# A change to a kernel

A Trainium2 kernel in raw Bass for eight cores. Each change is traced through the code before it is run; then its result is given, and at the end why.

## The inputs

From the reference program:

~~~python
kernel_name = 'mk_seq_preln_d1_jaxref_1024_888129'
def setup_inputs(seed: int = 0):
    np.random.seed(seed)
    _w = jnp.asarray
    def _L0_attn_setup():
        import jax, jax.numpy as jnp
        import numpy as np
        B, N, DIM = (2, 4096, 1024)
        H, DH, F = (16, 64, 256)
        key = jax.random.key(seed)
        ks = jax.random.split(key, 12)
        s = 1.0 / np.sqrt(DIM)
        inp = {'x': jax.random.normal(ks[0], (B, N, DIM), jnp.float32), 'Wq': jax.random.normal(ks[1], (DIM, H * DH), jnp.float32) * s, 'bq': jax.random.normal(ks[2], (H * DH,), jnp.float32) * 0.02, 'Wk': jax.random.normal(ks[3], (DIM, H * DH), jnp.float32) * s, 'bk': jax.random.normal(ks[4], (H * DH,), jnp.float32) * 0.02, 'Wv': jax.random.normal(ks[5], (DIM, H * DH), jnp.float32) * s, 'bv': jax.random.normal(ks[6], (H * DH,), jnp.float32) * 0.02, 'Wproj': jax.random.normal(ks[7], (H * DH, DIM), jnp.float32) * s, 'bproj': jax.random.normal(ks[8], (DIM,), jnp.float32) * 0.02, 'wq_feat': jax.random.normal(ks[9], (DH, F), jnp.float32) / np.sqrt(DH), 'wk_feat': jax.random.normal(ks[10], (DH, F), jnp.float32) / np.sqrt(DH)}
        return inp
    _L0_attn_in = _L0_attn_setup()
    def _L0_ffn_setup():
        import jax, jax.numpy as jnp
        import numpy as np
        D_MODEL = 1024
        D_FF = 4096
        NUM_EXPERTS = 8
        B, N = (16, 1024)
        key = jax.random.key(seed)
        ks = jax.random.split(key, 7)
        s_in = 1.0 / np.sqrt(D_MODEL)
        s_ff = 1.0 / np.sqrt(D_FF)
        return {'x': jax.random.normal(ks[0], (B, N, D_MODEL), dtype=jnp.float32), 'Wr': jax.random.uniform(ks[1], (D_MODEL, NUM_EXPERTS), jnp.float32, -s_in, s_in), 'br': jax.random.uniform(ks[2], (NUM_EXPERTS,), jnp.float32, -s_in, s_in), 'W1': jax.random.uniform(ks[3], (NUM_EXPERTS, D_MODEL, D_FF), jnp.float32, -s_in, s_in), 'b1': jax.random.uniform(ks[4], (NUM_EXPERTS, D_FF), jnp.float32, -s_in, s_in), 'W2': jax.random.uniform(ks[5], (NUM_EXPERTS, D_FF, D_MODEL), jnp.float32, -s_ff, s_ff), 'b2': jax.random.uniform(ks[6], (NUM_EXPERTS, D_MODEL), jnp.float32, -s_ff, s_ff)}
    _L0_ffn_in = _L0_ffn_setup()
    _d = {
        "L0_attn_x": _L0_attn_in["x"],
        "L0_attn_Wq": _L0_attn_in["Wq"],
        "L0_attn_bq": _L0_attn_in["bq"],
        "L0_attn_Wk": _L0_attn_in["Wk"],
        "L0_attn_bk": _L0_attn_in["bk"],
        "L0_attn_Wv": _L0_attn_in["Wv"],
        "L0_attn_bv": _L0_attn_in["bv"],
        "L0_attn_Wproj": _L0_attn_in["Wproj"],
        "L0_attn_bproj": _L0_attn_in["bproj"],
        "L0_attn_wq_feat": _L0_attn_in["wq_feat"],
        "L0_attn_wk_feat": _L0_attn_in["wk_feat"],
        "L0_ffn_Wr": _L0_ffn_in["Wr"],
        "L0_ffn_br": _L0_ffn_in["br"],
        "L0_ffn_W1": _L0_ffn_in["W1"],
        "L0_ffn_b1": _L0_ffn_in["b1"],
        "L0_ffn_W2": _L0_ffn_in["W2"],
        "L0_ffn_b2": _L0_ffn_in["b2"],
    }
    _x0 = _d["L0_attn_x"]
    _d["L0_attn_x"] = jax.random.normal(jax.random.fold_in(jax.random.key(seed), 1), (8, 8192, 1024), dtype=_x0.dtype)
    del _x0
    return _d
~~~

## The kernel

This version passes the check below. Parts that the changes do not touch are left out, as marked.

~~~python
import contextlib
import numpy as np
import ml_dtypes
import concourse.bass as bass
import concourse.mybir as mybir
from concourse.bass_utils import run_bass_kernel_spmd
F32 = mybir.dt.float32
BF16 = mybir.dt.bfloat16
I32 = mybir.dt.int32
AF = mybir.ActivationFunctionType
ALU = mybir.AluOpType
AXX = mybir.AxisListType.X
N_CORES = 8
SEQ = 8192
D = 1024
H = 16
FD = 256
DFF = 4096
NEXP = 8
TG = 512
NG = SEQ // TG
NSUB = SEQ // 128
NU = 8 * NG
# ... lines 24 to 32 stand in the diff
SMALL0 = 16512
MAIN0 = 20352
MAIN_END = MAIN0 + 204 * KB
W1_BLOCKS = [(0, 1), (1, 3), (3, 6), (6, 12), (12, 20), (20, 32)]
W2_BLOCKS = [(0, 8), (8, 18), (18, 25), (25, 32)]
F1_ORDER = [(t, fc) for f0, f1e in W1_BLOCKS for t in range(3) for fc in range(f0, f1e)]
F1_ORDER += [(t, fc) for t in range(3, NCT) for fc in range(32)]
F1_POS = {tf: i for i, tf in enumerate(F1_ORDER)}
F1_DONE = [max(F1_POS[(t, fc)] for fc in range(32)) + 1 for t in range(NCT)]
def build_program():
    nc = bass.Bass("TRN2", target_bir_lowering=False)
    x_d = nc.dram_tensor("x", [SEQ, D], F32, kind="ExternalInput")
    wq_d = nc.dram_tensor("wq", [2, 128, 8, 512], F32, kind="ExternalInput")
    wk_d = nc.dram_tensor("wk", [2, 128, 8, 512], F32, kind="ExternalInput")
    wv_d = nc.dram_tensor("wv", [2, 128, 8, 512], F32, kind="ExternalInput")
    wp_d = nc.dram_tensor("wp", [2, 128, 8, 512], F32, kind="ExternalInput")
    bc_d = nc.dram_tensor("bcols", [128, 16], F32, kind="ExternalInput")
    bvr_d = nc.dram_tensor("bvrep", [128, D], F32, kind="ExternalInput")
    bpr_d = nc.dram_tensor("bprep", [128, D], F32, kind="ExternalInput")
    wqf_d = nc.dram_tensor("wqf", [128, FD], F32, kind="ExternalInput")
    wkf_d = nc.dram_tensor("wkf", [128, FD], F32, kind="ExternalInput")
    wr_d = nc.dram_tensor("wr", [128, 512], F32, kind="ExternalInput")
    rc_d = nc.dram_tensor("rconst", [128, 24], F32, kind="ExternalInput")
    w1_d = nc.dram_tensor("w1", [NEXP * 32, 128, D], F32, kind="ExternalInput")
    b1_d = nc.dram_tensor("b1", [NEXP * 128, 32], F32, kind="ExternalInput")
# ... lines 58 to 64 stand in the diff
    y_scr = nc.dram_tensor("yscr", [SEQ, D], BF16, kind="Internal")
    ctx = contextlib.ExitStack()
    def at(name, shape, dt, off):
        return nc.alloc_sbuf_tensor_at(name, shape, dt, offset=off)
    small_at = [SMALL0]
    def small(name, shape, dt):
        n = 4 * int(np.prod(shape[1:]))
        t = at(name, shape, dt, small_at[0])
        small_at[0] += (n + 31) // 32 * 32
        assert small_at[0] <= MAIN0
        return t
    def main(name, shape, dt, kb):
        return at(name, shape, dt, MAIN0 + int(kb * KB))
# ... lines 78 to 87 stand in the diff
    cand = small("cand", [128, 8], F32)
    cand2 = small("cand2", [128, 8], F32)
    smax = small("smax", [128, 1], F32)
    eseli = small("eseli", [128, 1], I32)
    b1selT = small("b1selT", [128, 32], F32)
    bcols = small("bcols_s", [128, 16], F32)
    bkc, bqc = bcols[:, 0:8], bcols[:, 8:16]
    warm = small("warm", [128, 1], F32)
    bst = small("bst", [128, 48], F32)
    mv = [small(f"mv{i}", [128, 8], F32) for i in range(2)]
    lnv = [small(f"lnv{i}", [128, 4], F32) for i in range(2)]
    rstd = [small(f"rstd{i}", [128, 4], F32) for i in range(2)]
    bsty = small("bsty", [128, 48], F32)
    mvy = small("mvy", [128, 8], F32)
    lnvy = small("lnvy", [128, 4], F32)
    rstdy = small("rstdy", [128, 4], F32)
    nmy = small("nmy", [128, 4], F32)
    nmry = small("nmry", [128, 4], F32)
    wk = main("wk_s", [128, 2, 8, 512], BF16, 0)
    wv = main("wv_s", [128, 2, 8, 512], BF16, 16)
    wq = main("wq_s", [128, 2, 8, 512], BF16, 32)
    wp = main("wp_s", [128, 2, 8, 512], BF16, 48)
    xnT = [main(f"xnT{i}", [128, 8, TG], BF16, 64 + 8 * i) for i in range(2)]
# ... lines 111 to 122 stand in the diff
    wr = main("wr_s", [128, 512], F32, 120)
    qp = [main(f"qp{i}", [128, 2048], BF16, 128.25 + 4 * i) for i in range(RING)]
    y = [main(f"y{i}", [128, D], BF16, 172.25 + 2 * i) for i in range(8)]
    b0 = 188.25
# ... lines 127 to 138 stand in the diff
    b2rep = main("b2rep", [128, D], F32, 88)
    w2a = main("w2a", [128, 18, D], BF16, 92)
    w2b = main("w2b", [128, 14, D], BF16, 176)
    w2 = [w2a[:, i, :] for i in range(18)] + [w2b[:, i, :] for i in range(14)]
    hb = [main(f"hb{i}", [128, 32, TC], BF16, 128 + 16 * i) for i in range(3)]
# ... lines 144 to 157 stand in the diff
    s_const = sem("s_const")
    s_wkf = sem("s_wkf")
    s_wqf = sem("s_wqf")
# ... lines 161 to 164 left out
    s_ms = sem("s_memset")
    s_d = sem("s_dve_chain")
    s_xa = [sem(f"s_xa{i}") for i in range(8)]
    s_va = sem("s_va")
    s_ln = sem("s_ln")
# ... lines 170 to 177 left out
    s_vmm = sem("s_vmm")
    s_vev = sem("s_vev")
    s_kf = sem("s_kf")
# ... lines 181 to 202 stand in the diff
    s_x1 = sem("s_x1")
    s_x1st = [sem(f"s_x1st{i}") for i in range(8)]
    s_vy = sem("s_vy")
    s_rstdy = sem("s_rstdy")
# ... lines 207 to 212 stand in the diff
    s_rdve = sem("s_router_dve")
    s_rpe = sem("s_router_pe")
    s_gb1 = sem("s_gb1")
# ... lines 216 to 219 left out
    s_x1c = [sem(f"s_x1c{i}") for i in range(3)]
    s_f1 = sem("s_f1")
    s_hev = sem("s_hev")
# ... lines 223 to 229 stand in the diff
        elif n < Y_ACT[0]:
            eng.wait_ge(s_yd, n + 1)
        else:
            eng.wait_ge(s_yd, n + 1 - len(Y_ACT))
    def sp_prog(sp):
# ... lines 235 to 239 left out
        def load_xn(g):
            sp.wait_ge(s_xst[g % 2], 16 * (NG // 2))
            if g < 2:
                sp.wait_ge(s_vmm, 8 * (NG - 1 + g))
            else:
                sp.wait_ge(s_qmm, 8 * (g - 1))
            sp.dma_start(out=xnT[g % 2][:, :, :], in_=xn_scr[g]).then_inc(s_xnl[g % 2], 16)
        sp.dma_start(out=eye[:, :], in_=eye_d[:, :]).then_inc(s_eye, 16)
        for n in range(4):
            load_xa(n)
        sp.dma_start(out=bcols[:, :], in_=bc_d[:, :]).then_inc(s_bc, 16)
        sp.wait_ge(s_wk[0], 16)
        sp.dma_start(out=bvrep[:, :], in_=bvr_d[:, :]).then_inc(s_bv, 16)
        for n in range(4, 8):
            load_xa(n)
        sp.wait_ge(s_wv[1], 16)
# ... lines 256 to 262 stand in the diff
                for s in range(4):
                    load_xa(4 * (g + 2) + s)
            if g < 2:
# ... lines 266 to 279 left out
        for u in range(NSLOT + 1):
            if u % 8 == 1 and 2 <= (u + 15) // 8 < NG:
                load_xn((u + 15) // 8)
# ... lines 283 to 295 stand in the diff
                sp.dma_start(out=x1_scr[n * 128:(n + 1) * 128, :], in_=xb[n % 8][:, :]
                             ).then_inc(s_x1st[n % 8], 16)
            w = u - LAG_P - 6
            if w >= 0 and w % 4 < 2 and w // 4 < NSUB // 2:
                n = 2 * (w // 4) + w % 4
                wait_y(sp, n)
# ... lines 302 to 314 stand in the diff
        for t in range(NCT):
            if t + 3 < NCT:
                sp.wait_ge(s_f1, F1_DONE[t])
                load_yt(sp, t + 3)
            for n in (2 * t, 2 * t + 1):
# ... lines 320 to 322 left out
                if n + 3 < NSUB:
                    sp.wait_ge(s_ost[n % 3], 16 * (n // 3 + 1))
                    load_x1(sp, n + 3)
        for i in range(3):
            sp.wait_ge(s_ost[i], 16 * len(range(i, NSUB, 3)))
    def load_yt(sp, t):
        for n in (2 * t, 2 * t + 1):
            sp.wait_ge(s_yst[n % 8], 16 * (n // 8 + 1))
        sp.dma_start_transpose(out=ytc[t % 3][:, :, :], in_=y_scr[t * TC:(t + 1) * TC, :]
                               ).then_inc(s_ytc[t % 3], 16)
    def load_x1(sp, n):
        sp.wait_ge(s_x1st[n % 8], 16 * (n // 8 + 1))
        sp.dma_start(out=x1c[n % 3][:, :], in_=x1_scr[n * 128:(n + 1) * 128, :]
                     ).then_inc(s_x1c[n % 3], 16)
    def act_prog(act):
# ... lines 338 to 351 left out
        def rstd_y(j):
            s = 2 * (j % 2)
            rstd_of(s_vy, 2 * (j + 1), mvy[:, 2 * s + 1:2 * s + 4:2], lnvy[:, s:s + 2],
                    rstdy[:, s:s + 2], s_rstdy)
        def apply_y(n):
            s = n % 4
            c = 2 * (n - Y_ACT[0])
            act.activation(nmy[:, s:s + 1], mvy[:, 2 * s:2 * s + 1], AF.Copy, bias=0.0,
                           scale=-1.0).then_inc(s_nmr, 1)
            act.wait_ge(s_rstdy, n // 2 + 1)
            act.wait_ge(s_nmr, c + 1)
# ... lines 363 to 388 stand in the diff
            act.activation(xnT[g][:, 4 * half:4 * half + 4, s * 128:(s + 1) * 128],
                           PTb[n % 4][:, 0:512].rearrange("p (c t) -> p c t", t=128),
                           AF.Copy).then_inc(s_tev, 1)
        def k_ev(g, p):
            act.wait_ge(s_kmm, 8 * g + p + 1)
            act.activation(kT[:, p, :], PKV[p % 2] if g == 0 else PK[:, :], AF.Identity, bias=bkc[:, p:p + 1], scale=1.0
                           ).then_inc(s_kev, 1)
        def k_exp(g, p):
            n = 8 * g + p
            for par in range(2):
                act.wait_ge(s_kf, 2 * n + par + 1)
                if par == 0 and n >= 2:
                    act.wait_ge(s_ctx, n - 1)
# ... lines 402 to 408 stand in the diff
            if fc == 0 and u >= RING:
                act.wait_ge(s_n, u - RING + 1)
            act.activation(qp[u % RING][:, fc * 1024:(fc + 1) * 1024], PF[fc][:, :], AF.Exp
                           ).then_inc(s_qexp, 1)
        act.wait_ge(s_ms, 1)
# ... lines 414 to 427 left out
        for g in range(NG):
            for p in range(8):
# ... lines 430 to 432 left out
                if g + 1 < NG:
                    k_ev(g + 1, p)
                elif p >= 1:
                    if p == 1:
                        act.wait_ge(s_const, 16 * N_CONST)
                    q_ev(p - 1)
                if p == 4 and g + 3 < NG:
                    rstd_a(g + 3)
        for u in range(NSLOT + 1):
            if u + LAG_Q < NU:
                q_ev(u + LAG_Q)
# ... lines 444 to 453 stand in the diff
                for n in (w // 2, w // 2 + 1):
                    if n in Y_ACT:
                        apply_y(n)
        act.wait_ge(s_gb1, 16)
        for n, (t, fc) in enumerate(F1_ORDER):
            act.wait_ge(s_f1, n + 1)
            act.activation(hb[t % 3][:, fc, :], P1[n % 4], AF.Relu, bias=b1selT[:, fc:fc + 1],
                           scale=1.0).then_inc(s_hev, 1)
    def dve_prog(dve):
        n_d = [0]
        def mark(ins):
            n_d[0] += 1
            ins.then_inc(s_d, 1)
            return n_d[0]
        def stats_a(g, s):
# ... lines 469 to 472 left out
            c = mark(dve.bn_stats(bst[:, b + 6:b + 12], xa[n % 8][:, 512:1024]))
            dve.wait_ge(s_d, c)
# ... lines 475 to 477 left out
        def apply_a(g, s):
# ... lines 479 to 481 left out
            elif s == 0:
                dve.wait_ge(s_rstd, g + 4)
            if g in (2, 3):
                dve.wait_ge(s_tp, 8 * (g - 2) + 2 * s + 2)
            elif g >= 4 and s == 0:
                dve.wait_ge(s_xtr[g % 2], 64 * (g // 2 - 1))
# ... lines 488 to 500 stand in the diff
                dve.wait_ge(s_bv, 16)
            dve.wait_ge(s_vmm, 8 * g + p + 1)
            dve.tensor_tensor(v[g % 2][:, s, half * 8:half * 8 + 8, 0:64],
                              (PKV[p % 2] if g == 0 else PV[:, :])
# ... lines 505 to 547 stand in the diff
            b = 12 * s
            dve.wait_ge(s_x1, w + 1)
            c = mark(dve.bn_stats(bsty[:, b + 6 * half:b + 6 * half + 6],
# ... lines 551 to 556 stand in the diff
        def apply_y(n):
# ... lines 558 to 573 stand in the diff
            apply_a(0, s - 1)
        apply_a(0, 3)
# ... lines 576 to 583 left out
        for g in range(NG):
            for p in range(8):
                if p > 0:
                    c_acc(g, p - 1)
                elif g > 0:
                    c_acc(g - 1, 7)
                if g + 1 < NG:
# ... lines 591 to 593 left out
                if g + 3 < NG:
                    if p < 4:
# ... lines 596 to 630 stand in the diff
                          ).then_inc(s_rdve, 1)
        dve.wait_ge(s_rpe, 1)
        c = mark(dve.scalar_tensor_tensor(score[:, :], PK[:, 0:8], 1.0 / SEQ, rc[:, 0:8],
                                          ALU.mult, ALU.add))
        dve.wait_ge(s_d, c)
        c = mark(dve.reduce_max(smax[:, :], score[:, :], axis=AXX))
        dve.wait_ge(s_d, c)
        c = mark(dve.tensor_scalar(cand[:, :], score[:, :], smax[:, :], -8.0, ALU.is_ge,
                                   ALU.mult))
        dve.wait_ge(s_d, c)
        c = mark(dve.tensor_tensor(cand2[:, :], cand[:, :], rc[:, 8:16], ALU.add))
        dve.wait_ge(s_d, c)
        dve.tensor_reduce(eseli[:, :], cand2[:, :], AXX, ALU.min).then_inc(s_rdve, 1)
        dve.wait_ge(s_gb2, 16)
        for n in range(NSUB):
            xt = x1c[n % 3]
            dve.wait_ge(s_x1c[n % 3], 16 * (n // 3 + 1))
            c = mark(dve.tensor_tensor(xt[:, :], xt[:, :], b2rep[:, :], ALU.add))
            dve.wait_ge(s_d, c)
            for half in range(2):
                dve.wait_ge(s_f2, 2 * n + half + 1)
                dst = xt[:, half * 512:half * 512 + 512]
                dve.tensor_tensor(dst, P2[2 * (n % 2) + half], dst, ALU.add).then_inc(s_oc, 1)
    def pe_prog(pe):
        def t_a(g, p):
            n, s, half = 8 * g + p, p // 2, p % 2
            if half == 0:
# ... lines 658 to 660 left out
            for c in range(4):
                c0 = (4 * half + c) * 128
                i_t = pe.transpose(PTb[n % 4][:, c * 128:(c + 1) * 128],
                                   xn[g % 2][:, s, c0:c0 + 128], eye[:, :])
            i_t.then_inc(s_tp, 1)
        def k_proj(g, p):
            if p == 0 and g < 2:
                pe.wait_ge(s_tev, 8 * (g + 1))
            elif p == 0:
# ... lines 670 to 673 left out
            elif g == 1 and p == 0:
                pe.wait_ge(s_vev, 8)
# ... lines 676 to 679 left out
            for dc in range(8):
                i_k = pe.matmul(PKV[p % 2] if g == 0 else PK[:, :],
                                wk[:, p // 4, dc, (p % 4) * 128:(p % 4) * 128 + 128],
                                xnT[g % 2][:, dc, :], start=(dc == 0), stop=(dc == 7))
            i_k.then_inc(s_kmm, 1)
        def v_proj(g, p):
            s, half = p % 4, p // 4
            if g == 0 and s == 0:
                pe.wait_ge(s_wv[half], 16)
            if g == 0 and p < 2:
                pe.wait_ge(s_kev, 7 + p)
            elif g == 0:
                pe.wait_ge(s_vev, p - 1)
            else:
                pe.wait_ge(s_vev, 8 * g + p)
            for dc in range(8):
                i_v = pe.matmul(PKV[p % 2] if g == 0 else PV[:, :], xnT[g % 2][:, dc, s * 128:(s + 1) * 128],
                                wv[:, half, dc, :],
                                start=(dc == 0), stop=(dc == 7))
            i_v.then_inc(s_vmm, 1)
        def k_feat(g, p):
# ... lines 701 to 704 left out
            for s in range(4):
                for par in range(2):
                    i_f = pe.matmul(PF[par][:, s * 256:(s + 1) * 256],
                                    kT[64 * par:64 * par + 64, p, s * 128:(s + 1) * 128],
                                    wkf[64 * par:64 * par + 64, :], start=True, stop=True)
                    if s == 3:
                        i_f.then_inc(s_kf, 1)
        def k_ctx(g, p):
            n = 8 * g + p
            pe.wait_ge(s_kexp, 2 * n + 2)
            if p == 0:
# ... lines 716 to 755 stand in the diff
            pe.wait_ge(s_qev, u + 1)
            for fc in range(2):
                if u >= 1:
                    pe.wait_ge(s_qexp, 2 * u - 1 + fc)
                elif fc == 0:
                    pe.wait_ge(s_kexp, 2 * NU)
                for par in range(2):
                    i_f = pe.matmul(PF[fc][:, par * 512:(par + 1) * 512],
                                    wqf[64 * par:64 * par + 64, fc * 128:(fc + 1) * 128],
# ... lines 765 to 832 stand in the diff
        for p in range(8):
            k_proj(0, p)
# ... lines 835 to 840 left out
        pe.wait_ge(s_ms, 3)
        for g in range(NG):
            for p in range(8):
                k_feat(g, p)
                if g + 1 < NG:
                    k_proj(g + 1, p)
                elif p >= 1:
                    q_proj(p - 1)
                if p > 0:
                    k_ctx(g, p - 1)
                elif g > 0:
# ... lines 852 to 861 stand in the diff
                num(u - LAG_N)
            if 0 <= u - LAG_P < NU:
                proj(u - LAG_P)
            if u + LAG_Q < NU:
# ... lines 866 to 881 stand in the diff
        def f1(t, fc):
            n = F1_POS[(t, fc)]
            if n >= 4:
                pe.wait_ge(s_hev, n - 3)
            for dc in range(8):
                i_f = pe.matmul(P1[n % 4], w1[:, fc, dc, :],
                                ytc[t % 3][:, dc, :], start=(dc == 0), stop=(dc == 7))
            i_f.then_inc(s_f1, 1)
        def f2(t, k, fc0, fc1):
            st, half = k // 2, k % 2
            for fc in range(fc0, fc1):
                i_f = pe.matmul(P2[k], hb[t % 3][:, fc, st * 128:(st + 1) * 128],
                                w2[fc][:, half * 512:half * 512 + 512],
                                start=(fc == 0), stop=(fc == 31))
            if fc1 == 32:
                i_f.then_inc(s_f2, 1)
        for b, (f0, f1e) in enumerate(W1_BLOCKS):
            pe.wait_ge(s_gw1[b], 16)
            for t in range(3):
                if b == 0:
                    pe.wait_ge(s_ytc[t], 16)
                for fc in range(f0, f1e):
                    f1(t, fc)
        for t in range(NCT):
            pe.wait_ge(s_hev, F1_DONE[t])
            if t == 0:
                for q, (f0, f1e) in enumerate(W2_BLOCKS):
                    pe.wait_ge(s_gw2[q], 16)
                    for k in range(4):
                        f2(0, k, f0, f1e)
# ... lines 912 to 915 left out
            if t + 3 < NCT:
                pe.wait_ge(s_ytc[t % 3], 16 * ((t + 3) // 3 + 1))
# ... lines 918 to 923 stand in the diff
        pool.dma_start(out=wkf[:, :], in_=wkf_d[:, :]).then_inc(s_wkf, 16)
        for i in range(2):
# ... lines 926 to 928 left out
        pool.dma_start(out=wq[:, :, :, :], in_=wq_d.rearrange("i p d c -> p i d c")).then_inc(s_wq, 16)
        pool.wait_ge(s_kmm, 48)
# ... lines 931 to 942 stand in the diff
            pool.dma_start(out=w1[:, f0:f1e, :, :],
                           in_=w1_d[bass.ds(e * 32 + f0, f1e - f0), :, :]
# ... lines 945 to 949 left out
        for i in range(8):
            pool.wait_ge(s_x1st[i], 16 * (NSUB // 8))
# ... lines 952 to 954 left out
        for i in range(8):
            pool.wait_ge(s_yst[i], 16 * (NSUB // 8))
        w2_src = w2_d.rearrange("(k p) c -> p k c", p=128)
        for q, (f0, f1e) in enumerate(W2_BLOCKS):
            dst = w2a[:, f0:f1e, :] if f1e <= 18 else w2b[:, f0 - 18:f1e - 18, :]
            pool.dma_start(out=dst, in_=w2_src[:, bass.ds(e * 32 + f0, f1e - f0), :]
# ... lines 961 to 967 left out
    ctx.close()
# ... lines 969 to 974 left out
def _stage_inputs(L0_attn_x, L0_attn_Wq, L0_attn_bq, L0_attn_Wk, L0_attn_bk, L0_attn_Wv,
# ... lines 976 to 978 left out
    f32 = np.float32
    def c(a):
        return np.ascontiguousarray(np.asarray(a, dtype=f32))
    def rows(a):
        return np.ascontiguousarray(np.broadcast_to(c(a).reshape(1, -1), (128, a.size)))
    x = c(L0_attn_x)
# ... lines 985 to 1001 stand in the diff
        "wq": halves(L0_attn_Wq), "wk": halves(L0_attn_Wk), "wv": halves(L0_attn_Wv),
        "wp": halves(L0_attn_Wproj), "bcols": np.ascontiguousarray(np.concatenate(
            [c(L0_attn_bk).reshape(8, 128).T, c(L0_attn_bq).reshape(8, 128).T], axis=1)),
        "bvrep": rows(L0_attn_bv), "bprep": rows(L0_attn_bproj),
        "wqf": wqf, "wkf": wkf, "wr": wr, "rconst": rconst,
        "w1": np.ascontiguousarray(c(L0_ffn_W1).reshape(NEXP, 8, 128, 32, 128)
                                   .transpose(0, 3, 2, 1, 4)).reshape(NEXP * 32, 128, D),
        "b1": np.ascontiguousarray(c(L0_ffn_b1).reshape(NEXP, 32, 128).transpose(0, 2, 1)
# ... lines 1010 to 1016 stand in the diff
        m = dict(common)
        m["x"] = np.ascontiguousarray(x[core])
        in_maps.append(m)
    return in_maps
def kernel(**inputs):
# ... lines 1022 to 1024 left out
    out = np.stack([np.asarray(r["out"], dtype=np.float32) for r in res.results], axis=0)
    return out
~~~

## The check

Each version is built for the chip and then run in the instruction-level simulator with its race detector on. The run must end, and the outputs must be finite and agree with the reference within bounds. A version can fail by a data race, a semaphore race, a deadlock, NaN or inf, wrong values, a read of memory that it has not written, or a refusal by the build. The simulator fills memory that was never written with NaN and refuses most reads of bytes that still belong to an earlier tile.

## Change 1, to the kernel above

~~~diff
--- before.py
+++ after.py
@@ -24,9 +24,9 @@
 TC = 256
 NCT = SEQ // TC
 LAG_Q = 7
-LAG_N = 10
-LAG_P = 18
-RING = 11
+LAG_N = 2
+LAG_P = 12
+RING = 4
 NSLOT = NU + LAG_P + 8
 Y_ACT = range(52, 63)
 KB = 1024
@@ -58,7 +58,6 @@
     w2_d = nc.dram_tensor("w2", [NEXP * DFF, D], F32, kind="ExternalInput")
     b2_d = nc.dram_tensor("b2", [NEXP, D], F32, kind="ExternalInput")
     eye_d = nc.dram_tensor("eyebf", [128, 128], BF16, kind="ExternalInput")
-    eyef_d = nc.dram_tensor("eyef", [128, 128], F32, kind="ExternalInput")
     out_d = nc.dram_tensor("out", [SEQ, D], F32, kind="ExternalOutput")
     x1_scr = nc.dram_tensor("x1scr", [SEQ, D], F32, kind="Internal")
     xn_scr = nc.dram_tensor("xnscr", [NG, 128, 8, TG], BF16, kind="Internal")
@@ -78,10 +77,12 @@
     def sem(name):
         return ctx.enter_context(nc.semaphore(name))
     epscol = small("epscol", [128, 1], F32)
-    eyef = small("eyef_s", [128, 128], F32)
     ones128 = small("ones128", [128, 128], F32)
     part = small("part", [128, 1], F32)
-    ones32 = small("ones32", [128, 32], BF16)
+    self32 = small("self32", [128, 136], F32)
+    selb = small("selb", [128, 136], BF16)
+    dsm = small("dsm", [128, 8], F32)
+    rec = small("rec", [128, 8], F32)
     rc = small("rconst_s", [128, 24], F32)
     rsum = small("rsum", [128, 8], F32)
     score = small("score", [128, 8], F32)
@@ -111,12 +112,12 @@
     kT = main("kT", [128, 8, TG], BF16, 80)
     v = [main(f"v{i}", [128, 4, H, 65], BF16, 88 + 8.125 * i) for i in range(2)]
     kp = [main(f"kp{i}", [128, 2, 1024], BF16, 104.25 + 4 * i) for i in range(2)]
-    ctxacc = main("ctxacc", [65, H * FD], F32, 112.25)
+    ctxacc = main("ctxacc", [128, 32, 65], F32, 112.25)
     xa = [main(f"xa{i}", [128, D], F32, 128.25 + 4 * i) for i in range(8)]
     xn = [main(f"xn{i}", [128, 4, D], BF16, 160.25 + 8 * i) for i in range(2)]
     bvrep = main("bvrep_s", [128, D], F32, 176.25)
-    drow = [main(f"drow{i}", [128, 4 * TG], F32, 8 * i) for i in range(2)]
-    dinvb = [main(f"dinvb{i}", [128, TG], F32, 122 + 2 * i) for i in range(3)]
+    attk = [main(f"attk{i}", [128, 4, D], BF16, 8 * i) for i in range(2)]
+    yacc = main("yacc", [128, D], F32, 122)
     attT = [main(f"attT{i}", [128, 8, TG], BF16, 16 + 8 * i) for i in range(2)]
     qT = main("qT", [128, 8, TG], BF16, 80)
     xb = [main(f"xb{i}", [128, D], F32, 88 + 4 * i) for i in range(8)]
@@ -127,12 +128,9 @@
     eye = main("eye", [128, 128], BF16, b0)
     wqf = main("wqf_s", [128, FD], BF16, b0 + 0.25)
     wkf = main("wkf_s", [128, FD], BF16, b0 + 0.75)
-    ctxT = main("ctxT", [128, 32, 64], BF16, b0 + 1.25)
-    ks = main("ks", [128, 32, 32], BF16, b0 + 5.25)
+    ctxT = main("ctxT", [128, 32, 65], BF16, b0 + 1.25)
     bprep = main("bprep_s", [128, D], F32, b0 + 7.25)
     dsb = main("dsb", [128, TG], F32, b0 + 11.25)
-    dre = main("dre", [64, 64], F32, b0 + 13.25)
-    drr = main("drr", [64, 64], F32, b0 + 13.5)
     w1 = main("w1_s", [128, 32, 8, 128], BF16, 0)
     ytc = [main(f"ytc{i}", [128, 8, TC], BF16, 64 + 4 * i) for i in range(3)]
     x1c = [main(f"x1c{i}", [128, D], F32, 76 + 4 * i) for i in range(3)]
@@ -144,14 +142,14 @@
     PF = [ctx.enter_context(nc.psum_tensor(f"pf{i}", [128, 1024], F32)) for i in range(2)]
     PK = ctx.enter_context(nc.psum_tensor("pk", [128, 512], F32))
     PV = ctx.enter_context(nc.psum_tensor("pv", [128, 512], F32))
-    PC = ctx.enter_context(nc.psum_tensor("pc", [128, 512], F32))
-    PT = ctx.enter_context(nc.psum_tensor("pt", [128, 512], F32))
-    PTb = [b.bitcast(BF16) for b in (PT[:, :], PC[:, :], PF[1][:, 0:512], PF[1][:, 512:1024])]
-    PD = PC[:, :]
-    PX = [PV[:, :], PK[:, :]]
+    PN = ctx.enter_context(nc.psum_tensor("pn", [128, 1024], F32))
+    PC, PT = PN[:, 0:512], PN[:, 512:1024]
+    PTb = [b.bitcast(BF16) for b in (PT, PC, PF[1][:, 0:512], PF[1][:, 512:1024])]
+    PNv = PN[:, :].rearrange("p (b c) -> p b c", c=512)[:, :, 0:260
+                                                        ].rearrange("p b (k d) -> p b k d", d=65)
     PKV = [PK[:, :], PV[:, :]]
     P1 = [PF[0][:, 0:256], PF[0][:, 512:768], PF[1][:, 0:256], PF[1][:, 512:768]]
-    P2 = [PK[:, :], PV[:, :], PC[:, :], PT[:, :]]
+    P2 = [PK[:, :], PV[:, :], PC, PT]
     s_eye = sem("s_eye")
     s_bc = sem("s_bcols")
     s_bv = sem("s_bv")
@@ -181,22 +179,14 @@
     s_kexp = sem("s_kexp")
     s_ctx = sem("s_ctx")
     s_cev = sem("s_cev")
-    s_ctf = sem("s_ctf")
-    s_cfin = sem("s_cfin")
     s_xnl = [sem(f"s_xnl{i}") for i in range(2)]
     s_qmm = sem("s_qmm")
     s_qev = sem("s_qev")
     s_qf = sem("s_qf")
     s_qexp = sem("s_qexp")
-    s_dmm = sem("s_dmm")
-    s_dadd = sem("s_dadd")
-    s_dre = sem("s_dre")
-    s_drc = sem("s_drc")
-    s_drow = sem("s_drow")
-    s_shf = sem("s_shf")
-    s_drz = sem("s_drz")
     s_n = sem("s_n")
     s_att = sem("s_att")
+    s_atr = [sem(f"s_atr{i}") for i in range(4)]
     s_pr = sem("s_pr")
     s_xb = [sem(f"s_xb{i}") for i in range(8)]
     s_xbp = sem("s_xbp")
@@ -207,6 +197,7 @@
     s_yd = sem("s_y_dve")
     s_ya = sem("s_y_act")
     s_nmr = sem("s_nmr")
+    s_yacc = sem("s_yacc")
     s_ysm = sem("s_ysm")
     s_wr = sem("s_wr")
     s_yst = [sem(f"s_yst{i}") for i in range(8)]
@@ -223,7 +214,7 @@
     s_f2 = sem("s_f2")
     s_oc = sem("s_oc")
     s_ost = [sem(f"s_ost{i}") for i in range(3)]
-    N_CONST = 3
+    N_CONST = 2
     def wait_y(eng, n):
         if n in Y_ACT:
             eng.wait_ge(s_ya, n - Y_ACT[0] + 1)
@@ -256,7 +247,6 @@
         for n in range(8, 16):
             load_xa(n)
         sp.dma_start(out=bprep[:, :], in_=bpr_d[:, :]).then_inc(s_const, 16)
-        sp.dma_start(out=eyef[:, :], in_=eyef_d[:, :]).then_inc(s_const, 16)
         sp.dma_start(out=rc[:, :], in_=rc_d[:, :]).then_inc(s_const, 16)
         for g in range(NG):
             if 4 <= g + 2 < NG:
@@ -283,13 +273,20 @@
             if u % 2 == 1 and 0 <= (u - LAG_P + 8) // 2 < NSUB:
                 n = (u - LAG_P + 8) // 2
                 if n < 8:
-                    sp.wait_ge(s_cfin, 8)
+                    sp.wait_ge(s_cev, NU)
                     sp.wait_ge(s_qf, 2 * (u - 2))
                 else:
                     wait_y(sp, n - 8)
                     sp.wait_ge(s_x1st[n % 8], 16 * (n // 8))
                 sp.dma_start(out=xb[n % 8][:, :], in_=x_d[n * 128:(n + 1) * 128, :]
                              ).then_inc(s_xb[n % 8], 16)
+            if u >= 10 and (u - 10) % 8 < 4 and (u - 10) // 8 < NG:
+                g, s = (u - 10) // 8, (u - 10) % 8
+                sp.wait_ge(s_att, 8 * (g + 1))
+                if g >= 2:
+                    sp.wait_ge(s_pr, 8 * (g - 1))
+                sp.dma_start_transpose(out=attT[g % 2][:, :, s * 128:(s + 1) * 128],
+                                       in_=attk[g % 2][:, s, :]).then_inc(s_atr[s], 16)
             if u % 2 == 0 and 0 <= (u - LAG_P - 2) // 2 < NSUB:
                 n = (u - LAG_P - 2) // 2
                 sp.wait_ge(s_x1, 2 * n + 2)
@@ -302,13 +299,12 @@
                 sp.dma_start(out=y_scr[n * 128:(n + 1) * 128, :], in_=y[n % 8][:, :]
                              ).then_inc(s_yst[n % 8], 16)
             if u == 3:
-                sp.wait_ge(s_cfin, 8)
+                sp.wait_ge(s_cev, NU)
                 sp.dma_start(out=wr[:, :], in_=wr_d[:, :]).then_inc(s_wr, 16)
-            if u in (NU + 9, NU + 11, NU + 13):
-                if u == NU + 9:
-                    sp.wait_ge(s_qmm, NU)
-                    sp.wait_ge(s_qf, 2 * NU)
-                load_yt(sp, (u - NU - 9) // 2)
+            if u in (NU - 9, NU - 8, NU - 1):
+                t = (NU - 9, NU - 8, NU - 1).index(u)
+                sp.wait_ge(s_qmm, NU if t == 2 else NU - 8)
+                load_yt(sp, t)
         sp.wait_ge(s_gw1[2], 16)
         for n in range(3):
             load_x1(sp, n)
@@ -363,26 +359,10 @@
             act.activation(nmry[:, s:s + 1], nmy[:, s:s + 1], AF.Identity, bias=0.0,
                            scale=rstdy[:, s:s + 1]).then_inc(s_nmr, 1)
             act.wait_ge(s_nmr, c + 2)
-            act.wait_ge(s_ysm, (n - 8) // 2 + 1)
+            act.wait_ge(s_yacc, n - 7)
             act.wait_ge(s_yst[n % 8], 16 * (n // 8))
             act.activation(y[n % 8][:, :], xb[n % 8][:, :], AF.Identity,
                            bias=nmry[:, s:s + 1], scale=rstdy[:, s:s + 1]).then_inc(s_ya, 1)
-        def d_regroup(hf):
-            act.wait_ge(s_dadd, hf + 1)
-            if hf >= 1:
-                act.wait_ge(s_drc, hf)
-            act.dma_start(out=dre[:, :],
-                          in_=dsb[0:128:16, :].rearrange("h (a b) -> h a b", b=64)
-                          ).then_inc(s_dre, 16)
-        def d_back(hf):
-            act.wait_ge(s_drc, hf + 1)
-            if hf == 0:
-                act.wait_ge(s_drz, 2)
-            if hf >= 2:
-                act.wait_ge(s_shf, 4 * (hf - 1))
-            for r0 in (0, 32):
-                act.dma_start(out=drow[hf % 2][r0:128:64, :].rearrange("p (a b) -> p a b", b=64),
-                              in_=drr[:, :]).then_inc(s_drow, 16)
         def t_ev(g, p):
             n, s, half = 8 * g + p, p // 2, p % 2
             act.wait_ge(s_tp, n + 1)
@@ -402,7 +382,7 @@
                 act.activation(kp[p % 2][:, par, :], PF[par][:, :], AF.Exp).then_inc(s_kexp, 1)
         def q_ev(n):
             act.wait_ge(s_qmm, n + 1)
-            act.activation(qT[:, n % 8, :], PX[(n - LAG_Q) % 2] if n >= LAG_Q else PK[:, :], AF.Identity,
+            act.activation(qT[:, n % 8, :], PK[:, :], AF.Identity,
                            bias=bqc[:, n % 8:n % 8 + 1], scale=1.0).then_inc(s_qev, 1)
         def q_exp(u, fc):
             act.wait_ge(s_qf, 2 * u + fc + 1)
@@ -444,10 +424,6 @@
             if u < NU:
                 q_exp(u, 0)
                 q_exp(u, 1)
-            if u % 4 == 0 and 4 <= u <= NU:
-                d_regroup(u // 4 - 1)
-            if u % 4 == 2 and 6 <= u <= NU + 2:
-                d_back((u - 6) // 4)
             w = u - LAG_P - 4
             if w >= 0 and w % 4 == 0 and w < NU:
                 rstd_y(w // 4)
@@ -488,13 +464,18 @@
             dve.tensor_scalar(xn[g % 2][:, s, :], xa[n % 8][:, :],
                               mv[g % 2][:, 2 * s:2 * s + 1], rstd[g % 2][:, s:s + 1], ALU.subtract, ALU.mult).then_inc(s_aff, 1)
         def c_acc(g, p):
-            dst = ctxacc[:, p * 512:(p + 1) * 512]
+            src = PC[:, 0:260].rearrange("p (a b) -> p a b", b=65)
+            dst = ctxacc[:, 4 * p:4 * p + 4, :]
             dve.wait_ge(s_ctx, 8 * g + p + 1)
             if g == 0:
-                dve.tensor_copy(dst, PC[0:65, :]).then_inc(s_cev, 1)
+                dve.tensor_copy(dst, src).then_inc(s_cev, 1)
             else:
                 dve.wait_ge(s_cev, 8 * (g - 1) + p + 1)
-                dve.tensor_tensor(dst, PC[0:65, :], dst, ALU.add).then_inc(s_cev, 1)
+                if g < NG - 1:
+                    dve.tensor_tensor(dst, src, dst, ALU.add).then_inc(s_cev, 1)
+                else:
+                    dve.tensor_tensor(ctxT[:, 4 * p:4 * p + 4, :], src, dst, ALU.add
+                                      ).then_inc(s_cev, 1)
         def v_ev(g, p):
             s, half = p % 4, p // 4
             if g == 0 and p == 0:
@@ -505,43 +486,29 @@
                               .rearrange("p (a b) -> p a b", b=64),
                               bvrep[:, half * 512:half * 512 + 512]
                               .rearrange("p (a b) -> p a b", b=64), ALU.add).then_inc(s_vev, 1)
-        def c_fin(p):
-            pv = PT[:, 0:260].rearrange("p (a b) -> p a b", b=65)
-            dve.wait_ge(s_ctf, p + 1)
-            dve.tensor_copy(ctxT[:, 4 * p:4 * p + 4, :], pv[:, :, 0:64])
-            dve.tensor_copy(ks[:, 4 * p:4 * p + 4, 16 * (p % 2)], pv[:, :, 64]).then_inc(s_cfin, 1)
         def att(n):
             g, p = n // 8, n % 8
             dve.wait_ge(s_n, n + 1)
-            dve.wait_ge(s_shf, n + 1)
+            c = mark(dve.tensor_scalar(dsm[:, :].rearrange("p (b k) -> p b k", k=4),
+                                       PNv[:, :, :, 64], 1e-6, None, ALU.add))
+            dve.wait_ge(s_d, c)
+            c = mark(dve.reciprocal(rec[:, :], dsm[:, :]))
+            dve.wait_ge(s_d, c)
             if p == 0 and g >= 2:
-                dve.wait_ge(s_pr, 8 * (g - 1))
-            dve.tensor_tensor(attT[g % 2][:, p, :], PX[(n + LAG_N) % 2], dinvb[n % 3][:, :], ALU.mult
-                              ).then_inc(s_att, 1)
-        def spread(n):
-            dve.wait_ge(s_drow, 32 * (n // 4 + 1))
-            if n >= 3:
-                dve.wait_ge(s_att, n - 2)
-            dve.stream_shuffle(dinvb[n % 3][:, :],
-                               drow[n // 4 % 2][:, (n % 4) * TG:(n % 4 + 1) * TG],
-                               [0] * 32).then_inc(s_shf, 1)
-        def d_add(hf):
-            dve.wait_ge(s_dmm, hf + 1)
-            if hf >= 1:
-                dve.wait_ge(s_dre, 16 * hf)
-            dve.tensor_scalar(dsb[:, :], PD, 1e-6, None, ALU.add).then_inc(s_dadd, 1)
-        def d_rec(hf):
-            dve.wait_ge(s_dre, 16 * (hf + 1))
-            if hf >= 1:
-                dve.wait_ge(s_drow, 32 * hf)
-            dve.reciprocal(drr[:, :], dre[:, :]).then_inc(s_drc, 1)
+                for s in range(4):
+                    dve.wait_ge(s_atr[s], 16 * (g - 1))
+            dve.tensor_tensor(attk[g % 2][:, :, p * 128:(p + 1) * 128]
+                              .rearrange("p s (b d) -> p b s d", d=64),
+                              PNv[:, :, :, 0:64],
+                              rec[:, :].rearrange("p (b k) -> p b k", k=4).unsqueeze(3)
+                              .to_broadcast([128, 2, 4, 64]), ALU.mult).then_inc(s_att, 1)
         def x1_ev(w):
             n, half = w // 2, w % 2
             dve.wait_ge(s_pr, w + 1)
             if half == 0:
                 dve.wait_ge(s_xbp, n + 1)
             dst = xb[n % 8][:, half * 512:half * 512 + 512]
-            dve.tensor_tensor(dst, PX[(w + LAG_P + 1) % 2], dst, ALU.add).then_inc(s_x1, 1)
+            dve.tensor_tensor(dst, PV[:, :], dst, ALU.add).then_inc(s_x1, 1)
         def stats_y(w):
             n, half = w // 2, w % 2
             s = n % 4
@@ -551,6 +518,10 @@
                                   xb[n % 8][:, half * 512:half * 512 + 512]))
             if half == 1:
                 dve.wait_ge(s_d, c)
+                if n >= 4:
+                    dve.wait_ge(s_rstdy, (n - 4) // 2 + 1)
+                if n - 4 in Y_ACT:
+                    dve.wait_ge(s_nmr, 2 * (n - 4 - Y_ACT[0]) + 1)
                 dve.bn_aggr(mvy[:, 2 * s:2 * s + 2],
                             bsty[:, b:b + 12].rearrange("p (a b) -> p a b", b=6)
                             ).then_inc(s_vy, 1)
@@ -558,16 +529,18 @@
             s = n % 4
             dve.wait_ge(s_rstdy, n // 2 + 1)
             if n >= 8:
-                dve.wait_ge(s_ysm, (n - 8) // 2 + 1)
+                dve.wait_ge(s_yacc, n - 7)
                 dve.wait_ge(s_yst[n % 8], 16 * (n // 8))
             dve.tensor_scalar(y[n % 8][:, :], xb[n % 8][:, :], mvy[:, 2 * s:2 * s + 1],
                               rstdy[:, s:s + 1], ALU.subtract, ALU.mult).then_inc(s_yd, 1)
         dve.memset(epscol[:, :], 1e-5).then_inc(s_ms, 1)
         for i in range(2):
             dve.memset(v[i][:, :, :, 64:65], 1.0).then_inc(s_ms, 1)
-        dve.memset(ks[:, :, :], 0.0).then_inc(s_ms, 1)
         dve.memset(ones128[:, :], 1.0).then_inc(s_ms, 1)
-        dve.memset(ones32[:, :], 1.0).then_inc(s_ms, 1)
+        for t in (self32, selb):
+            dve.memset(t[:, 0:8], 0.0).then_inc(s_ms, 1)
+            dve.memset(t[:, 8:16], 1.0).then_inc(s_ms, 1)
+            dve.memset(t[:, 16:136], 0.0).then_inc(s_ms, 1)
         stats_a(0, 0)
         for s in range(1, 4):
             stats_a(0, s)
@@ -596,35 +569,22 @@
                         stats_a(g + 3, p)
                     else:
                         apply_a(g + 3, p - 4)
-                if g == NG - 1 and p >= 2:
-                    if p == 2:
-                        dve.wait_ge(s_ms, 5)
-                    c_fin(p - 2)
         for u in range(NSLOT + 1):
             if u == 0:
                 c_acc(NG - 1, 7)
-                c_fin(6)
-            if u == 1:
-                c_fin(7)
-            if u % 4 == 1 and 5 <= u <= NU + 1:
-                d_add((u - 5) // 4)
             if 0 <= u - LAG_N < NU:
                 att(u - LAG_N)
             if 0 <= u - LAG_P < NU:
                 x1_ev(u - LAG_P)
                 stats_y(u - LAG_P)
-            if 0 <= u - LAG_N + 1 < NU:
-                spread(u - LAG_N + 1)
             w = u - LAG_P - 5
             if w >= 0 and w % 4 < 2 and w // 4 < NSUB // 2:
                 n = 2 * (w // 4) + w % 4
                 if n not in Y_ACT:
                     apply_y(n)
-            if u % 4 == 2 and 6 <= u <= NU + 2:
-                d_rec((u - 6) // 4)
         dve.wait_ge(s_wr, 16)
-        dve.wait_ge(s_ysm, NSUB // 2)
-        c = mark(dve.scalar_tensor_tensor(dsb[:, :], PT[:, :], 1.0, wr[:, :], ALU.mult,
+        dve.wait_ge(s_ysm, 1)
+        c = mark(dve.scalar_tensor_tensor(dsb[:, :], PT, 1.0, wr[:, :], ALU.mult,
                                           ALU.mult, accum_out=part[:, :]))
         dve.wait_ge(s_d, c)
         dve.tensor_scalar(rsum[:, :], rc[:, 16:24], part[:, :], None, ALU.mult
@@ -716,40 +676,26 @@
                 pe.wait_ge(s_vev, 8 * (g + 1))
             if n >= 1:
                 pe.wait_ge(s_cev, n)
-            for par in range(2):
+            for i in range(4):
+                par, fc = i // 2, i % 2
                 for s in range(4):
-                    i_c = pe.matmul(PC[0:65, par * 256:(par + 1) * 256],
+                    f0 = s * 256 + fc * 128
+                    i_c = pe.matmul(PC[:, 65 * i:65 * i + 65],
+                                    kp[p % 2][:, par, f0:f0 + 128],
                                     v[g % 2][:, s, 2 * p + par, :],
-                                    kp[p % 2][:, par, s * 256:(s + 1) * 256],
                                     start=(s == 0), stop=(s == 3))
             i_c.then_inc(s_ctx, 1)
-        def ctx_t(p):
-            pe.wait_ge(s_cev, 8 * (NG - 1) + p + 1)
-            if p >= 1:
-                pe.wait_ge(s_cfin, p)
-            for i in range(4):
-                c0 = p * 512 + i * 128
-                i_t = pe.transpose(PT[:, i * 65:(i + 1) * 65], ctxacc[:, c0:c0 + 128],
-                                   eyef[0:65, 0:65])
-            i_t.then_inc(s_ctf, 1)
         def q_proj(n):
-            g, p, u = n // 8, n % 8, n - LAG_Q
+            g, p = n // 8, n % 8
             if p == 0:
                 pe.wait_ge(s_xnl[g % 2], 16 * (g // 2 + 1))
             if n == 0:
                 pe.wait_ge(s_wq, 16)
                 pe.wait_ge(s_kev, NU)
-            elif u < 0:
+            else:
                 pe.wait_ge(s_qev, n)
-            elif u == 0:
-                pe.wait_ge(s_vev, NU)
-            elif u < LAG_N:
-                pe.wait_ge(s_qev, n - 1)
-            else:
-                pe.wait_ge(s_att, u - LAG_N + 1)
             for dc in range(8):
-                i_q = pe.matmul(PX[u % 2] if u >= 0 else PK[:, :],
-                                wq[:, p // 4, dc, (p % 4) * 128:(p % 4) * 128 + 128],
+                i_q = pe.matmul(PK[:, :], wq[:, p // 4, dc, (p % 4) * 128:(p % 4) * 128 + 128],
                                 xnT[g % 2][:, dc, :], start=(dc == 0), stop=(dc == 7))
             i_q.then_inc(s_qmm, 1)
         def q_feat(u):
@@ -765,68 +711,34 @@
                                     qT[64 * par:64 * par + 64, u % 8, :], start=True, stop=True)
                 i_f.then_inc(s_qf, 1)
         def num(n):
-            p, u = n % 8, n + LAG_N
-            if n == 0:
-                pe.wait_ge(s_cfin, 8)
-            if u > LAG_P:
-                pe.wait_ge(s_x1, u - LAG_P)
-            else:
-                pe.wait_ge(s_qev, u + LAG_Q - 1)
+            p = n % 8
+            pe.wait_ge(s_cev, NU)
+            if n >= 1:
+                pe.wait_ge(s_att, n)
             pe.wait_ge(s_qexp, 2 * n + 2)
-            for fc in range(2):
-                for par in range(2):
-                    c0 = fc * 1024 + par * 512
-                    i_n = pe.matmul(PX[u % 2][64 * par:64 * par + 64, :],
-                                    ctxT[:, 4 * p + 2 * par + fc, :],
-                                    qp[n % RING][:, c0:c0 + 512], start=(fc == 0),
-                                    stop=(fc == 1))
+            for par in range(2):
+                for s in range(4):
+                    c0 = par * 512 + s * 65
+                    for fc in range(2):
+                        f0 = fc * 1024 + par * 512 + s * 128
+                        i_n = pe.matmul(PN[:, c0:c0 + 65], qp[n % RING][:, f0:f0 + 128],
+                                        ctxT[:, 4 * p + 2 * par + fc, :],
+                                        start=(fc == 0), stop=(fc == 1))
             i_n.then_inc(s_n, 1)
-        def den(hf):
-            if hf == 0:
-                pe.wait_ge(s_cfin, 8)
-            else:
-                pe.wait_ge(s_dadd, hf)
-            pe.wait_ge(s_qexp, 8 * (hf + 1))
-            for k in range(2):
-                for fc in range(2):
-                    for j in range(4):
-                        pair, par = 4 * hf + 2 * (j % 2) + k, j // 2
-                        c0 = fc * 1024 + par * 512
-                        i_d = pe.matmul(PD[32 * j:32 * j + 32, :],
-                                        ks[:, 4 * (pair % 8) + 2 * par + fc, :],
-                                        qp[pair % RING][:, c0:c0 + 512],
-                                        start=(k == 0 and fc == 0),
-                                        stop=(k == 1 and fc == 1))
-            i_d.then_inc(s_dmm, 1)
         def proj(w):
-            g, s, half, u = w // 8, (w % 8) // 2, w % 2, w + LAG_P
-            if w % 8 == 0:
-                pe.wait_ge(s_att, 8 * (g + 1))
+            g, s, half = w // 8, (w % 8) // 2, w % 2
+            if half == 0:
+                pe.wait_ge(s_atr[s], 16 * (g + 1))
             if w == 0:
                 pe.wait_ge(s_wp, 16)
-            if u - 1 + LAG_Q < NU:
-                pe.wait_ge(s_qev, u + LAG_Q)
-            elif u - 1 - LAG_N < NU:
-                pe.wait_ge(s_att, u - LAG_N)
+                pe.wait_ge(s_vev, NU)
             else:
-                pe.wait_ge(s_x1, w - 1)
+                pe.wait_ge(s_x1, w)
             for dc in range(8):
-                i_p = pe.matmul(PX[(u + 1) % 2], attT[g % 2][:, dc, s * 128:(s + 1) * 128],
+                i_p = pe.matmul(PV[:, :], attT[g % 2][:, dc, s * 128:(s + 1) * 128],
                                 wp[:, half, dc, :],
                                 start=(dc == 0), stop=(dc == 7))
             i_p.then_inc(s_pr, 1)
-        def y_sum(j):
-            wait_y(pe, 2 * j)
-            wait_y(pe, 2 * j + 1)
-            if j == 0:
-                pe.wait_ge(s_ms, 6)
-            for half in range(2):
-                for k in range(2):
-                    r0 = 32 * (half + 2 * k)
-                    i_s = pe.matmul(PT[r0:r0 + 32, :], ones32[:, :],
-                                    y[(2 * j + k) % 8][:, half * 512:half * 512 + 512],
-                                    start=(j == 0), stop=(j == NSUB // 2 - 1))
-            i_s.then_inc(s_ysm, 1)
         pe.wait_ge(s_eye, 16)
         for p in range(8):
             t_a(0, p)
@@ -852,10 +764,6 @@
                     k_ctx(g - 1, 7)
                 if g + 1 < NG:
                     v_proj(g + 1, p)
-                if g == NG - 1 and p >= 2:
-                    if p == 2:
-                        pe.wait_ge(s_const, 16 * N_CONST)
-                    ctx_t(p - 2)
         pe.wait_ge(s_wqf, 16)
         for u in range(NSLOT):
             if 0 <= u - LAG_N < NU:
@@ -866,16 +774,21 @@
                 q_proj(u + LAG_Q)
             if u == 0:
                 k_ctx(NG - 1, 7)
-                ctx_t(6)
-            if u == 1:
-                ctx_t(7)
             if u < NU:
                 q_feat(u)
-            if u % 4 == 0 and 4 <= u <= NU:
-                den(u // 4 - 1)
-            w = u - LAG_P - 7
-            if w >= 0 and w % 4 == 0 and w // 4 < NSUB // 2:
-                y_sum(w // 4)
+        pe.wait_ge(s_ms, 10)
+        pe.wait_ge(s_att, NU)
+        pe.wait_ge(s_yacc, NSUB - 2)
+        for half in range(2):
+            pe.matmul(PT, self32[:, 8 - 8 * half:136 - 8 * half],
+                      yacc[:, half * 512:half * 512 + 512], start=(half == 0), stop=False)
+        for n in (NSUB - 2, NSUB - 1):
+            wait_y(pe, n)
+            for half in range(2):
+                i_s = pe.matmul(PT, selb[:, 8 - 8 * half:136 - 8 * half],
+                                y[n % 8][:, half * 512:half * 512 + 512], start=False,
+                                stop=(n == NSUB - 1 and half == 1))
+        i_s.then_inc(s_ysm, 1)
         pe.wait_ge(s_rdve, 1)
         pe.matmul(PK[:, 0:8], ones128[:, :], rsum[:, :], start=True, stop=True
                   ).then_inc(s_rpe, 1)
@@ -918,6 +831,14 @@
                 for fc in range(32):
                     f1(t + 3, fc)
     def pool_prog(pool):
+        def y_add(n):
+            wait_y(pool, n)
+            if n == 0:
+                pool.tensor_copy(yacc[:, :], y[0][:, :]).then_inc(s_yacc, 1)
+            else:
+                pool.wait_ge(s_yacc, n)
+                pool.tensor_tensor(yacc[:, :], yacc[:, :], y[n % 8][:, :], ALU.add
+                                   ).then_inc(s_yacc, 1)
         pool.wait_ge(s_xa[0], 16)
         for i in range(2):
             pool.dma_start(out=wk[:, i, :, :], in_=wk_d[i]).then_inc(s_wk[i], 16)
@@ -931,12 +852,14 @@
         pool.dma_start(out=wp[:, :, :, :], in_=wp_d.rearrange("i p d c -> p i d c")).then_inc(s_wp, 16)
         pool.wait_ge(s_const, 16 * N_CONST)
         pool.wait_ge(s_kmm, NU)
-        for i in range(2):
-            pool.memset(drow[i][:, :], 1.0).then_inc(s_drz, 1)
         for n in range(NSUB):
             pool.wait_ge(s_xb[n % 8], 16 * (n // 8 + 1))
             pool.tensor_tensor(xb[n % 8][:, :], xb[n % 8][:, :], bprep[:, :], ALU.add
                                ).then_inc(s_xbp, 1)
+            if n >= 8:
+                y_add(n - 8)
+        for n in range(NSUB - 8, NSUB - 2):
+            y_add(n)
         pool.wait_ge(s_rdve, 2)
         e = pool.value_load(eseli[0:1, 0:1])
         for b, (f0, f1e) in enumerate(W1_BLOCKS):
@@ -985,17 +908,15 @@
     wqf = np.ascontiguousarray(np.concatenate([c(L0_attn_wq_feat)] * 2, axis=0))
     wkf = np.ascontiguousarray(np.concatenate([c(L0_attn_wk_feat)] * 2, axis=0))
     eyebf = np.eye(128, dtype=np.float32).astype(ml_dtypes.bfloat16)
-    eyef = np.eye(128, dtype=f32)
     wrt = c(L0_ffn_Wr).T
-    wr = np.zeros((4, 32, 512), dtype=f32)
-    for j in range(4):
-        wr[j, 0:NEXP] = wrt[:, (j % 2) * 512:(j % 2) * 512 + 512]
-    wr = wr.reshape(128, 512)
+    wr = np.zeros((128, 512), dtype=f32)
+    wr[0:NEXP] = wrt[:, 0:512]
+    wr[NEXP:2 * NEXP] = wrt[:, 512:1024]
     rconst = np.zeros((128, 24), dtype=f32)
     rconst[:, 0:8] = c(L0_ffn_br)[None, :]
     rconst[:, 8:16] = np.arange(8, dtype=f32)[None, :] + 8.0
-    for j in range(4):
-        rconst[32 * j:32 * j + NEXP, 16:24] = np.eye(NEXP, dtype=f32)
+    for j in range(2):
+        rconst[NEXP * j:NEXP * (j + 1), 16:24] = np.eye(NEXP, dtype=f32)
     def halves(a):
         return np.ascontiguousarray(c(a).reshape(8, 128, 2, 512).transpose(2, 1, 0, 3))
     common = {
@@ -1010,7 +931,7 @@
                                    ).reshape(NEXP * 128, 32),
         "w2": c(L0_ffn_W2).reshape(NEXP * DFF, D),
         "b2": c(L0_ffn_b2).reshape(NEXP, D),
-        "eyebf": eyebf, "eyef": eyef,
+        "eyebf": eyebf,
     }
     in_maps = []
     for core in range(N_CORES):
~~~

### Trace

**Step 1. The diff in order.**
- Constants: LAG_N 2, LAG_P 12, RING 4, so NSLOT = 128+20 = 148.
- `eyef` is gone. `self32`, `selb`, `dsm`, `rec` are new small tensors.
- `ctxacc` becomes [128,32,65]. `attk` (0–16 KB) and `yacc` (122–126) replace `drow` and `dinvb`. `ctxT` grows to 65 columns. `ks`, `dre`, `drr` go.
- PSUM: `PN` covers two banks, with PC and PT as its halves. PX is removed: q_proj uses PK, proj uses PV.
- Semaphores: the denominator set goes; `s_atr[4]` and `s_yacc` arrive; N_CONST is 2.
- SP: transposes attk to attT; `load_yt` moves earlier; `s_cfin` waits become `s_cev` NU.
- ACT: regroup DMAs go; apply_y waits on `s_yacc`.
- DVE: c_acc, att, x1_ev, the stats_y guards and the memsets change.
- PE: k_ctx and num are reoriented, den/ctx_t/y_sum are removed, a final column sum is added.
- Pool: y_add. Host: wr and rconst rows change.

**Step 2. Space.** Small tensors: epscol 32, ones128 512, part 32, self32 and selb 544 each, dsm and rec 64, rc 96, rsum to eseli 192, b1selT 128, bcols 64, warm 32, bst 192, mv/lnv/rstd 192, bsty 192, five y tensors 160. The total is 2976 against 3840 bytes. PSUM holds 4+1+1+2 = 8 banks. `ctxT` is 4160 B and ends at b0+5.32, below bprep at b0+7.25.

**Step 3. Do new overlaps lack an order?** `ctxacc` is 8320 B, 112.25–120.375, over xb[6], xb[7] and wr (120–122). Both loads follow `sp.wait_ge(s_cev, NU)`, and the last c_acc is the last reader of ctxacc. That count also covers v and kp, since each c_acc waits on s_ctx. `yacc` meets only w2a, which Pool loads after `s_rdve` 2, hence after the PE sum. `attk` covers wk and `attT` covers wv; att follows s_n, which PE issues after the last projections, and the skill states that matmuls complete in program order. Ordered.

**Step 4. Context layout.** kp columns `s*256+fc*128` are the features of sub-tile s. `lhsT` [128 tokens,128], `rhs` v [128,65] give [128,65] at PC column 65*i, at most 260. Slot `4p+2par+fc` is the one num reads. Each `start=True` clears the bank's bits, but the four groups run one after another, so finished data stays (the Trainium skill's PSUM page: bits are cleared, not data). `pe.wait_ge(s_cev, n)` guards PC.

**Step 5. num and att.** qp column `fc*1024+par*512+s*128` matches how q_feat fills PF. Each of eight groups runs fc 0, 1 consecutively. PNv is [128,2,4,65]; only written columns are read, and column 64 is the denominator. att's output `p s (b d) -> p b s d` has three free dims, as do its inputs; one tensor input is in PSUM. Is rec overwritten early? Reciprocal n+1 follows s_n n+2, and num(n+1) waits `s_att` n+1. The same wait guards both PN banks; num(0) waits s_cev 128.

**Step 6. Ring and single buffers.** q_exp(4) waits s_n 1, so qp[0] is free; generally `s_n >= u-3` means num(u-4) is done. PE slot u: num(u-2) wants s_qexp 2u-2, and ACT reaches that in slot u-2. q_proj(u+7) wants s_qev u+7, given by q_ev(u+6) in ACT slot u-1. q_proj(0) waits s_kev 128 before using PK. proj(0) waits s_vev 128, proj(w) waits s_x1 w. No cycle here.

**Step 7. Transposes.** Group g, sub s is issued in SP slot 8g+10+s after s_att 8(g+1), which DVE meets in slot 8g+9. proj(8g+2s) runs in slot 8g+2s+12. Group 0: slots 10–13 against 12, 14, 16, 18. Last group: slots 130–133, inside 148.

Can two DMAs share one s_atr? Group g+1 uses slots 8g+18..21. Earlier x1 stores have waited s_x1 8g+4, 8g+6, 8g+6, 8g+8 respectively, so the sub-tile of group g was already consumed by proj. Full counts are therefore unambiguous. attk reuse waits all four s_atr at 16(g-1); attT reuse waits s_pr 8(g-1). Output chunk dc equals p, row is par*64+d, matching wp. The visible transposes here and in load_yt are all issued on SP, one stream.

**Step 8. SP deadlock?** xb(n) loads in slot 2n+5; for n≥8 it waits y(n-8), made by slot 2n+1. x1_ev(2n) comes in slot 2n+12. At slot 8g+9, load_xn(g+3) wants s_qmm 8g+16, met in PE slot 8g+8. Each wait points to an earlier slot.

**Step 9. Pool chain.** Iteration n adds bias to xb(n), then y_add(n-8). apply_y(n) wants s_yacc n-7, that is y_add(n-8), in Pool iteration n; its xb(n) is loaded well earlier. Each y_add waits `s_yacc` n, which orders the accumulator. The tail adds 56..61 to reach 62, PE's wait. y[n%8] is overwritten only after its s_yacc and s_yst.

**Step 10. stats_y guards.** bn_aggr(n) in slot 2n+13 waits rstdy for n-4, and for ACT tiles s_nmr 2(n-56)+1, produced by ACT slot 2n+8 at the latest. apply_y(n-4) on DVE precedes it. No loop.

**Step 11. load_yt.** ytc[0], ytc[1] lie in xnT[0] (64–72); its last user is group 14, and s_qmm 120 covers it. ytc[2] lies in xnT[1] and waits 128. Their y rows 0..5 were stored far earlier and s_yst is waited.

**Step 12. Final sum.** Memsets total 1+2+1+6 = 10, as waited. `self32[:,8:136]` puts ones in output rows 0–7, `[:,0:128]` in rows 8–15; host wr and rconst match. Only the first matmul starts the group and all 128 rows are written. PT is free after s_att 128. y 62 and 63 are awaited by wait_y. fp32 pairs with fp32, bf16 with bf16.

**Step 13. Lost waits.** PE's s_const wait went with ctx_t; DVE's rc read is covered through Pool's `s_const` wait and s_xbp. The order of the last y stores against hb[2] is altered by this diff, since `load_yt` moves ahead of them, and is not traced here.

**Step 14. Weighing.** No fault is found. The riskiest access is the reuse of attk and attT around SP's transposes, closed by the four s_atr waits and `s_pr` 8*(g-1). Remaining risk is builder acceptance of the multi-dimensional att operands and the SBUF-source transpose. The forecast is a pass.

Verdict before the run: it passes the check (chance of passing: 82 in 100).

### Result

The version passed the check. It also gave the right result on a Trainium2 chip.

## Why change 1 passed

A near version failed with a data race:

~~~text
RaceCondition: Single-core race (core 0)
WRITE(mvy_68) without proper synchronization with prior op READ(mvy_68) which is Activation instruction #892, but this WRITE is only synchronized with Activation instructions through #891.
Prior Instruction I-3634 : ACT Activation out=[dt.float32@lnvy_69_set:[[4, 128], [1, 2]]] in=[dt.float32@mvy_68_set+1:[[8, 128], [2, 2]], dt.float32@epscol_43_set:[[1, 128], [1, 1]], 1, 0] func=ActivationFunctionType.Ln  update:S[s_ln]++1
Current Instruction I-8508 : DVE BNStatsAggregate out=[dt.float32@mvy_68_set:[[8, 128], [1, 2]]] in=[dt.float32@bsty_67_set:[[48, 128], [1, 12]]]  update:S[s_vy]++1
~~~

From that version to this one:

~~~diff
--- before.py
+++ after.py
@@ -519,4 +519,8 @@
             if half == 1:
                 dve.wait_ge(s_d, c)
+                if n >= 4:
+                    dve.wait_ge(s_rstdy, (n - 4) // 2 + 1)
+                if n - 4 in Y_ACT:
+                    dve.wait_ge(s_nmr, 2 * (n - 4 - Y_ACT[0]) + 1)
                 dve.bn_aggr(mvy[:, 2 * s:2 * s + 2],
                             bsty[:, b:b + 12].rearrange("p (a b) -> p a b", b=6)
~~~

The weakest place is the reuse of `mvy`: its slot is `s = n % 4`, so `bn_aggr` for tile n overwrites what ACT reads for tile n-4. For most tiles DVE's own `apply_y(n-4)` has already waited on `s_rstdy`. Tiles in `Y_ACT = range(52, 63)` are applied on ACT, so DVE has no such wait.

In the kernel before the change, PE closed this. `y_sum(j)` ran `wait_y` for tiles 2j and 2j+1 just ahead of `proj(4j+8)`, the first projection of tile 2j+4, and `x1_ev` waits for that projection. The change removes `y_sum`.

The near version lacked the added lines and raced exactly there: the Ln reading `mvy_68` against the later `BNStatsAggregate`, ordered only through Activation #891 while the Ln is #892. The printed slot is 0, so the tile is likely 56 or 60.

`dve.wait_ge(s_rstdy, (n - 4) // 2 + 1)` closes that Ln read. `dve.wait_ge(s_nmr, 2 * (n - 4 - Y_ACT[0]) + 1)` closes the other reader, `nmy`'s read of the mean.

The deciding rule, that a write needs a wait covering an earlier read on another engine, comes from the message and agrees with the skill page on independent engines.

The trace in hindsight. The forecast was right. Step 10 decided it: it read the two added waits and its slots recount correctly (2n+13 for `bn_aggr`, 2n+8 at the latest for `s_nmr`), but tested them mainly for a loop and did not say which race they close. Step 13 listed lost waits without `y_sum`'s `wait_y` calls, and step 14 named attk/attT as the riskiest access instead of `mvy`.

One number is false, in step 2: "ends at b0+5.32"; 1.25 + 4160/1024 gives 5.3125, without effect.

The result settles the step 14 doubts about the att operands and the SBUF-source transpose. Step 13 left the order against hb[2] untraced; the pass settles it for the checker, and the chip run gave right values.

To carry over. When a change removes a block whose waits stalled one engine, trace which later writes on other engines those waits ordered indirectly, and check that each rotating slot still has a wait covering every reader on another engine, including tiles handled by a different engine than the rest.
